# A change to a kernel

A Trainium2 kernel in raw Bass. Each change is traced through the code before it is run; then its result is given, and at the end why.

## The inputs

From the reference program:

~~~python
kernel_name = 'mk_conv_attn_hybrid_d2_conv_nhwc256_r2_bd814d'
~~~

The reference program's inputs, by name, type and shape:

~~~text
x: float32 [4, 32, 32, 128]
L0_conv_Wq: float32 [128, 128]
L0_conv_Wk: float32 [128, 128]
L0_conv_Wv: float32 [128, 128]
L0_conv_w_lr: float32 [128]
L0_conv_w_forget: float32 [128]
L0_conv_w_eta: float32 [128]
L0_conv_w1_0: float32 [128, 256]
L0_conv_w2_0: float32 [256, 128]
L0_conv_w1_1: float32 [128, 256]
L0_conv_w2_1: float32 [256, 128]
L1_attn_Wt: float32 [128, 32]
L1_attn_Wx: float32 [128, 32]
L1_attn_bh: float32 [32]
L1_attn_Wa: float32 [32, 1]
L1_attn_ba: float32 [1]
L1_ffn_Wr: float32 [128, 8]
L1_ffn_br: float32 [8]
L1_ffn_ln_g: float32 [8, 128]
L1_ffn_ln_b: float32 [8, 128]
L1_ffn_W1: float32 [8, 128, 512]
L1_ffn_b1: float32 [8, 512]
L1_ffn_W2: float32 [8, 512, 128]
L1_ffn_b2: float32 [8, 128]
~~~

## The kernel

This version passes the check below. Parts that the changes do not touch are left out, as marked.

~~~python
from contextlib import ExitStack
import concourse.bass as bass
from concourse import mybir
F32 = mybir.dt.float32
BF16 = mybir.dt.bfloat16
ALU = mybir.AluOpType
ACT = mybir.ActivationFunctionType
AX = mybir.AxisListType
B, T, C, D = 4, 32, 32, 128
S = T * C
NT = B * S // 128
DE = 256
# ... lines 13 to 15 left out
E = 8
H = 512
# ... lines 18 to 20 left out
C_ID, C_MEAN, C_GRP, C_BAND, C_EDGE, C_RANK, C_SEL = 0, 128, 256, 384, 544, 800, 808
C_ALL = C_SEL + 512
PARAMS = ("21", "11", "10", "20")
def prepare(nc, st, sb, inp, consts):
    sem = lambda name: st.enter_context(nc.semaphore(name))
# ... lines 26 to 28 left out
    with ExitStack() as ctx:
# ... lines 30 to 35 left out
        mv = ctx.enter_context(nc.sbuf_tensor("mv", [128, B, 2], F32))
# ... lines 37 to 46 left out
        load_x, load_c, load_w, load_p = sem("load_x"), sem("load_c"), sem("load_w"), sem("load_p")
# ... lines 48 to 56 left out
        with nc.Block() as block:
            @block.sync
            def _(sp):
# ... lines 60 to 63 left out
                sp.dma_start(sb["x1"][:, :, :], inp["x"].rearrange("b t c d -> (b t c) d").rearrange("(n p) d -> p n d", p=128)).then_inc(sb["load_xb"], 16)
            @block.scalar
            def _(act):
                for a, k in ((0, "L0_conv_Wq"), (128, "L0_conv_Wk"), (256, "L0_conv_Wv")):
                    act.dma_start(wcat[:, a:a + 128], inp[k]).then_inc(load_w, 16)
                for i, k in enumerate(("L0_conv_w_lr", "L0_conv_w_forget", "L0_conv_w_eta")):
                    act.dma_start(wcat[:, 384 + i:385 + i], inp[k].rearrange("(d a) -> d a", a=1)).then_inc(load_w, 16)
# ... lines 71 to 75 left out
                for g in range(T // 4):
                    act.wait_ge(xt_done, g + 1)
                    nc.scalar.copy(xf[:, 4 * g:4 * g + 4, :, :].rearrange("p t b c -> p (t b c)"), ps[g % 4][:, :]).then_inc(xf_ready, 1)
# ... lines 79 to 83 left out
                def k_turned(g):
                    act.wait_ge(qk_turned, 2 * g + 2)
                    nc.scalar.copy(sb["kf"][:, 4 * g:4 * g + 4, :].rearrange("p t n -> p (t n)"), ps[6 + g % 2][:, :]).then_inc(qk_ready, 1)
                for t in range(T):
                    act.wait_ge(proj_done, t + 1)
                    nc.scalar.copy(proj[:, t, :], ps[t % 4][:, 0:NP]).then_inc(proj_ready, 1)
# ... lines 90 to 103 left out
            def _(pe):
                cst = sb["cst"]
                ident = cst[:, C_ID:C_ID + 128]
                pe.wait_ge(load_c, 16)
                pe.wait_ge(load_x, 64)
                for t in range(T):
                    if t % 4 == 0 and t >= 16:
                        pe.wait_ge(xf_ready, t // 4 - 3)
                    i = nc.tensor.transpose(ps[(t // 4) % 4][:, 128 * (t % 4):128 * (t % 4) + 128], xs[:, t, :], ident)
# ... lines 113 to 119 left out
                pe.wait_ge(load_w, 16 * 6)
# ... lines 121 to 131 left out
                for g in range(T // 4):
# ... lines 133 to 135 left out
                    for j in range(2):
                        if g >= 2:
                            pe.wait_ge(q_copied, g - 1)
                        for i in range(4):
                            t = 4 * g + i
                            src = proj[:, t, 0:128] if j == 0 else sb["ktok"][:, t, :]
                            m = nc.tensor.transpose(ps[4 + 2 * j + g % 2][:, 128 * i:128 * i + 128], src, ident)
# ... lines 143 to 148 left out
            def _(dve):
# ... lines 150 to 157 left out
                for b in range(B):
                    i = nc.vector.bn_aggr(mv[:, b, :], bst[:, b, :, :].rearrange("p h s -> p (h s)"))
                i.then_inc(gn_chain, 1)
                dve.wait_ge(gn_chain, 2)
                nc.vector.tensor_copy(me[:, :, 0], mv[:, :, 0])
                for b in range(B):
                    i = nc.vector.scalar_tensor_tensor(out=me[:, b, 1:2], in0=mv[:, b, 0:1], scalar=mv[:, b, 0:1],
                                                       in1=mv[:, b, 1:2], op0=ALU.mult, op1=ALU.add)
# ... lines 166 to 173 left out
                nc.vector.scalar_tensor_tensor(out=gvar[:, :], in0=gvar[:, :], scalar=1e-5, in1=ge[:, :, 1],
                                               op0=ALU.add, op1=ALU.add).then_inc(gn_chain, 1)
# ... lines 176 to 181 left out
                for b in range(B):
                    nc.vector.tensor_scalar(xg[:, :, b, :], xf[:, :, b, :], grs[:, b:b + 1], gneg[:, b:b + 1],
                                            ALU.mult, ALU.add).then_inc(xg_ready, 1)
                for c in range(NCK):
                    st_ = slice(CH * c, CH * c + CH)
                    dve.wait_ge(sq_ready, c + 1)
                    nc.vector.tensor_reduce(ss[:, st_, :], squares(c).rearrange("p t (j f) -> p t j f", j=2), AX.X, ALU.add).then_inc(nrm_chain, 1)
# ... lines 189 to 197 left out
                for b in range(B):
                    nc.vector.tensor_copy(sb["coef"][:, :, b], gates[:, b, 1, :])
                    nc.vector.tensor_scalar(sb["coef"][:, :, 4 + b], gates[:, b, 0, :], -1.0, 1.0, ALU.mult, ALU.add)
# ... lines 201 to 207 left out
def learn(nc, st, sb):
    sem = lambda name: st.enter_context(nc.semaphore(name))
    with ExitStack() as ctx:
        def buf(name, shape):
            return ctx.enter_context(nc.sbuf_tensor("l_" + name, shape, F32))
# ... lines 213 to 226 left out
        def bank(name, n=1):
            return ctx.enter_context(nc.psum_tensor("lp_" + name, [128, 512 * n], F32))
# ... lines 229 to 235 left out
        wt_done, wt_ready = sem("l_wt"), sem("l_wt_ready")
# ... lines 237 to 259 left out
        def rotated(engine, forward, backward):
            forward(-1, grads=False)
            with engine.Fori(0, T - 1) as t:
# ... lines 263 to 266 left out
        with nc.Block() as block:
            @block.gpsimd
            def _(pool):
# ... lines 270 to 274 left out
                def ahead(t, k, i):
                    pool.wait_ge(em_ready, t * 3 + i)
                    pool.wait_ge(q_ready, t * 3 + i)
                    nc.gpsimd.tensor_tensor(P[k][:, :, :], P[k][:, :, :], eM[k][:, :, :], ALU.add).then_inc(p_ready, 1)
                def forward(p, grads=True, steps=True):
                    if grads:
                        ahead(p, "11", 3)
                        pool.wait_ge(q21_ready, p + 1)
                        for h in range(2):
                            pool.wait_ge(mom_ready, p * 8 + 8 + G21 + h + 1)
                            nc.gpsimd.tensor_tensor(W["21"][:, half(h), :], Q21[:, half(h), :], M["21"][:, half(h), :], ALU.add).then_inc(w_ready["21"], 1)
# ... lines 286 to 303 left out
            def _(act):
# ... lines 305 to 316 left out
                def feature(t, n, dst, width):
                    act.wait_ge(turned, t * 6 + n)
                    nc.scalar.copy(dst[:, :], ps_t[:, 0:width]).then_inc(gf_ready, 1)
                def wt(t, n, k, h):
                    act.wait_ge(wt_done, t * 6 + n + h + 1)
                    nc.scalar.copy(flat(WT[k][:, half(h), :]), wt_bank(k, h)).then_inc(wt_ready, 1)
                def masked(dst, src, ready):
                    for b in range(B):
                        i = nc.scalar.copy(dst[rows(b), b, :], src[rows(b), :])
# ... lines 326 to 332 left out
                def forward(p, grads=True, steps=True):
# ... lines 334 to 340 left out
                    nc.scalar.copy(cf[:, :], step_of(t, "coef")).then_inc(cf_in, 1)
# ... lines 342 to 352 left out
                def backward(t):
# ... lines 354 to 368 left out
                    for b in range(B):
                        i = nc.scalar.copy(km[rows(b), b, :], sb["ktok"][rows(b), bass.ds(t, 1), :].rearrange("p a n -> p (a n)"))
# ... lines 371 to 373 left out
                    nc.scalar.copy(g0c[:, :], g[0][:, :]).then_inc(g0c_ready, 1)
# ... lines 375 to 378 left out
                for k, p in (("20", ps_a), ("21", ps_t)):
                    for b in range(B):
                        i = nc.scalar.copy(W[k][:, b, :], p[:, 0:256])
# ... lines 382 to 386 left out
            def _(dve):
                def momentum(t, k, n, b):
                    dve.wait_ge(grad_done, t * 8 + n + b // 2 + 1)
                    i = nc.vector.scalar_tensor_tensor(out=M[k][:, b, :], in0=M[k][:, b, :], scalar=cf[:, b:b + 1],
                                                       in1=grad_bank(n, b // 2)[:, 256 * (b % 2):256 * (b % 2) + 256],
                                                       op0=ALU.mult, op1=ALU.add)
                    if b % 2:
                        i.then_inc(mom_ready, 1)
                def update(t, k, n, i, h):
                    dve.wait_ge(p_ready, t * 3 + i)
                    dve.wait_ge(grad_done, t * 8 + n + h + 1)
                    nc.vector.tensor_tensor(flat(W[k][:, half(h), :]), flat(P[k][:, half(h), :]), grad_bank(n, h), ALU.add).then_inc(w_ready[k], 1)
                def momentum_after(t, k, n, h):
                    nc.vector.tensor_tensor(flat(M[k][:, half(h), :]), flat(eM[k][:, half(h), :]), grad_bank(n, h), ALU.add).then_inc(mom_ready, 1)
                def slope_in(t, l):
                    dve.wait_ge(pre_ready, t * 4 + 2 * l + 2)
                    nc.vector.scalar_tensor_tensor(out=u[l][:, :], in0=aq[l][:, :], scalar=1.0, in1=ca[l][:, :],
                                                   op0=ALU.add, op1=ALU.mult).then_inc(u_ready[l], 1)
                    nc.vector.scalar_tensor_tensor(out=dd[l][:, :], in0=aq[l][:, :], scalar=1.0 / 3.0, in1=ca[l][:, :],
                                                   op0=ALU.add, op1=ALU.mult).then_inc(u_ready[l], 1)
                def slope_out(t, l):
                    dve.wait_ge(tanh_ready[l], t * 2 + 2)
                    dve.wait_ge(u_ready[l], t * 2 + 2)
                    nc.vector.scalar_tensor_tensor(out=dd[l][:, :], in0=tq[l][:, :], scalar=-1.0, in1=dd[l][:, :],
                                                   op0=ALU.add, op1=ALU.mult).then_inc(slope_ready[l], 1)
                    dve.wait_ge(slope_ready[l], t * 2 + 1)
                    nc.vector.scalar_tensor_tensor(out=gp[l][:, :], in0=th[l][:, :], scalar=0.5, in1=dd[l][:, :],
                                                   op0=ALU.mult, op1=ALU.add).then_inc(slope_ready[l], 1)
                def slope_times(t, l, p, n):
                    dve.wait_ge(slope_ready[l], t * 2 + 2)
                    dve.wait_ge(mm_done, t * 7 + n)
                    nc.vector.scalar_tensor_tensor(out=da[l][:, :], in0=gp[l][:, :], scalar=0.5, in1=p[:, 0:256],
                                                   op0=ALU.add, op1=ALU.mult).then_inc(chain, 1)
                def forward(p, grads=True, steps=True):
# ... lines 421 to 431 left out
                    if steps:
                        dve.wait_ge(mm_done, t * 7 + H1)
                        nc.vector.tensor_tensor(h1[:, :], ps_h[:, 0:128], step_of(t, "ktok"), ALU.add).then_inc(chain, 1)
                    if grads:
                        update(p, "11", G11, 3, 1)
                    if steps:
                        dve.wait_ge(chain, t * 6 + K_H1)
                        dve.wait_ge(cf_in, t + 1)
                        nc.vector.scalar_tensor_tensor(out=hv[:, :], in0=h1[:, :], scalar=cf[:, 8:9], in1=step_of(t, "vs"),
                                                       op0=ALU.mult, op1=ALU.subtract).then_inc(chain, 1)
# ... lines 442 to 449 left out
                def backward(t):
# ... lines 451 to 453 left out
                    nc.vector.scalar_tensor_tensor(out=dp[:, :], in0=ps_h[:, 0:128], scalar=cf[:, 8:9], in1=hv[:, :],
                                                   op0=ALU.mult, op1=ALU.add).then_inc(chain, 1)
# ... lines 456 to 459 left out
                    nc.vector.tensor_tensor(dh1[:, :], ps_h[:, 0:128], dp[:, :], ALU.add).then_inc(chain, 1)
# ... lines 461 to 476 left out
            def _(pe):
                ident = sb["cst"][:, C_ID:C_ID + 128]
# ... lines 479 to 490 left out
                def turn(x, width):
                    for h in range(width // 128):
                        i = nc.tensor.transpose(ps_t[:, 128 * h:128 * h + 128], x[:, 128 * h:128 * h + 128], ident)
                    i.then_inc(turned, 1)
                def turn_w(k, h):
                    for j in range(4):
                        i = nc.tensor.transpose(wt_bank(k, h)[:, 128 * j:128 * j + 128],
                                                W[k][:, 2 * h + j // 2, 128 * (j % 2):128 * (j % 2) + 128], ident)
                    i.then_inc(wt_done, 1)
# ... lines 500 to 504 left out
                def forward(p, grads=True, steps=True):
# ... lines 506 to 532 left out
                    if steps:
                        pe.wait_ge(wt_ready, t * 6 + X20 + 2)
# ... lines 535 to 549 left out
                def backward(t):
# ... lines 551 to 554 left out
                    pe.wait_ge(wt_ready, t * 6 + X21 + 2)
# ... lines 556 to 566 left out
                    pe.wait_ge(wt_ready, t * 6 + X11 + 2)
# ... lines 568 to 577 left out
                for k, p in (("20", ps_a), ("21", ps_t)):
                    for h in range(2):
                        i = nc.tensor.transpose(p[:, 128 * h:128 * h + 128], sb["first" + k][:, 128 * h:128 * h + 128], ident)
# ... lines 581 to 583 left out
def read_out(nc, st, sb, inp):
    sem = lambda name: st.enter_context(nc.semaphore(name))
    with ExitStack() as ctx:
        def buf(name, shape):
            return ctx.enter_context(nc.sbuf_tensor("r_" + name, shape, F32))
# ... lines 589 to 592 left out
        bst = buf("bst", [128, NT, 6])
        ps_a0, ps_a1 = (ctx.enter_context(nc.psum_tensor("rp_a" + n, [128, 1024], F32)) for n in "01")
        ps_h, ps_z, ps_x = (ctx.enter_context(nc.psum_tensor("rp_" + n, [128, 512], F32)) for n in "hzx")
# ... lines 596 to 600 left out
        x1_ready, st_ready, mv_ready = sem("r_x1"), sem("r_st"), sem("r_mv")
        N = B * S // 512
        order = ("10", "20", "11", "21")
        def q(n):
            return sb["qf"][:, n // 2, 16 * (n % 2):16 * (n % 2) + 16, :].rearrange("p t c -> p (t c)")
        with nc.Block() as block:
            @block.scalar
            def _(act):
                for k in range(N + 2):
                    if k < N:
                        act.wait_ge(a0_done, k + 1)
                        if k >= 2:
                            act.wait_ge(h_done, k - 1)
                        nc.scalar.activation(g0[k % 2][:, :], ps_a0[:, :], ACT.Gelu_apprx_tanh).then_inc(g0_ready, 1)
                    if k >= 2:
                        n = k - 2
                        act.wait_ge(a1_done, n + 1)
                        if n >= 2:
                            act.wait_ge(z_done, n - 1)
                        nc.scalar.activation(g1[n % 2][:, :], ps_a1[:, :], ACT.Gelu_apprx_tanh).then_inc(g1_ready, 1)
# ... lines 621 to 627 stand in the diff
                    m.then_inc(wm_turned, 1)
                for k in range(N + 4):
                    if k < N:
                        pe.wait_ge(wf_ready, 1)
                        if k >= 1:
                            pe.wait_ge(g0_ready, k)
                        for h in range(2):
# ... lines 635 to 640 stand in the diff
                        pe.wait_ge(g0_ready, n + 1)
                        if n >= 1:
                            pe.wait_ge(h_ready, n)
                        for h in range(2):
                            i = nc.tensor.matmul(ps_h[:, :], wf["20"][:, 128 * h:128 * h + 128], g0[n % 2][:, 512 * h:512 * h + 512],
                                                 start=h == 0, stop=h == 1)
                        i.then_inc(h_done, 1)
                    if 2 <= k <= N + 1:
                        n = k - 2
                        pe.wait_ge(wf_ready, 3)
                        pe.wait_ge(h_ready, n + 1)
                        if n >= 1:
                            pe.wait_ge(g1_ready, n)
                        for h in range(2):
                            i = nc.tensor.matmul(ps_a1[:, 512 * h:512 * h + 512], wf["11"][:, 128 * h:128 * h + 128], h1[n % 4][:, :],
                                                 start=True, stop=True)
                        i.then_inc(a1_done, 1)
                    if 3 <= k <= N + 2:
                        n = k - 3
# ... lines 660 to 663 left out
                        for h in range(2):
                            i = nc.tensor.matmul(ps_z[:, :], wf["21"][:, 128 * h:128 * h + 128], g1[n % 2][:, 512 * h:512 * h + 512],
                                                 start=h == 0, stop=h == 1)
                        i.then_inc(z_done, 1)
                    if 4 <= k:
# ... lines 669 to 672 left out
                        for i in range(4):
                            m = nc.tensor.transpose(ps_x[:, 128 * i:128 * i + 128], z[n % 2][:, 128 * i:128 * i + 128], ident)
                        m.then_inc(x_done, 1)
            @block.vector
            def _(dve):
                for i, k in enumerate(order):
                    w = wm.get(k, wf[k])
                    nc.vector.tensor_reduce(w[:, :], sb["w" + k][:, :, :].rearrange("p b n -> p n b"), AX.X, ALU.add).then_inc(wf_sum, 1)
                    dve.wait_ge(wf_sum, i + 1)
                    nc.vector.tensor_scalar(w[:, :], w[:, :], 1.0 / B, None, ALU.mult).then_inc(wf_ready, 1)
                    if k in wm:
                        dve.wait_ge(wm_turned, 1 if k == "20" else 2)
                        nc.vector.tensor_copy(wf[k][:, :], ps_z[:, 0:256] if k == "20" else ps_x[:, 0:256]).then_inc(wt_copied, 1)
                for k in range(1, N + 5):
                    if k <= N:
# ... lines 688 to 692 left out
                        nc.vector.tensor_tensor(h1[n % 4][:, :], ps_h[:, :], q(n), ALU.add).then_inc(h_ready, 1)
                    if 3 <= k <= N + 2:
# ... lines 695 to 699 left out
                        nc.vector.tensor_tensor(z[n % 2][:, :], ps_z[:, :], h1[n % 4][:, :], ALU.add).then_inc(z_ready, 1)
                    if 4 <= k <= N + 3:
# ... lines 702 to 704 left out
                        x1 = sb["x1"][:, 4 * n:4 * n + 4, :].rearrange("p t f -> p (t f)")
                        nc.vector.tensor_tensor(x1, ps_x[:, :], x1, ALU.add).then_inc(x1_ready, 1)
                    if 5 <= k:
                        n = k - 5
                        dve.wait_ge(x1_ready, n + 1)
                        for i in range(4):
                            m = nc.vector.bn_stats(bst[:, 4 * n + i, :], sb["x1"][:, 4 * n + i, :])
                        m.then_inc(st_ready, 1)
                        dve.wait_ge(st_ready, n + 1)
                        for i in range(4):
                            m = nc.vector.bn_aggr(sb["mv"][:, 4 * n + i, :], bst[:, 4 * n + i, :])
                        m.then_inc(mv_ready, 1)
def attend(nc, st, sb, inp):
    sem = lambda name: st.enter_context(nc.semaphore(name))
    HALF = WIN // 2
    QL, QN = WIN - 1, (WIN - 1) + S + WIN
    R = 8
    GR = WIN // 4
    SPAN = S + WIN
    NTB = S // 128
    with ExitStack() as ctx:
        def buf(name, shape):
            return ctx.enter_context(nc.sbuf_tensor("t_" + name, shape, F32))
        xl = buf("xl", [128, NT, 128])
        xlf = buf("xlf", [128, NT * 128])
# ... lines 730 to 733 left out
        hs = [buf(f"h{i}", [128, SPAN]) for i in range(R)]
# ... lines 735 to 741 left out
        std, rstd = buf("std", [128, NT]), buf("rstd", [128, NT])
        bst = buf("bst", [128, NT, 6])
# ... lines 744 to 765 left out
        def add(ns, eng, i):
# ... lines 767 to 769 left out
            nc_out = hs[i % R][:, :].rearrange("p (g i) -> p g i", i=WIN)
# ... lines 771 to 773 left out
            ns.tensor_tensor(nc_out, qv, kv, ALU.add).then_inc(sum_ready[on_pool(i)], 1)
        with nc.Block() as block:
# ... lines 776 to 791 left out
            def _(pool):
# ... lines 793 to 804 left out
                for i in range(WIN):
                    if on_pool(i):
                        add(nc.gpsimd, pool, i)
            @block.scalar
            def _(act):
                act.wait_ge(ve, 1)
                nc.scalar.activation(std[:, :], std[:, :], ACT.Sqrt).then_inc(std_ready, 1)
                for g in range(NT // 4):
                    act.wait_ge(xl_turned, g + 1)
                    nc.scalar.copy(xlf[:, 512 * g:512 * g + 512], ps[g % 2][:, :]).then_inc(xlf_ready, 1)
                act.wait_ge(cleared, 4)
                act.wait_ge(load, 16 * 7)
                for h in range(2):
# ... lines 818 to 820 left out
                    nc.scalar.copy(kp[:, HALF + 512 * h:HALF + 512 * h + 512], ps[4 + h][:, :]).then_inc(qk_ready, 1)
                for i in range(WIN):
                    act.wait_ge(sum_ready[on_pool(i)], nth(i))
                    t0 = -starts(order[i])[1]
                    nc.scalar.activation(hs[i % R][:, t0:t0 + S], hs[i % R][:, t0:t0 + S], ACT.Tanh).then_inc(tanh_ready, 1)
                act.wait_ge(e_done, GR)
                for h in range(2):
                    nc.scalar.copy(es[:, 512 * h:512 * h + 512], ps_e[:, 512 * h:512 * h + 512]).then_inc(es_ready, 1)
                act.wait_ge(soft, 3)
                nc.scalar.activation(e[:, :, :, :], e[:, :, :, :], ACT.Exp).then_inc(exp_ready, 1)
                for n in range(NTB):
# ... lines 832 to 834 left out
                    nc.scalar.copy(at1[n % 2][:, :], ps[n % 2][:, :])
                    nc.scalar.copy(at2[n % 2][:, :], ps[2 + n % 2][0:32, :]).then_inc(at_ready, 1)
            @block.tensor
            def _(pe):
                ident = sb["cst"][:, C_ID:C_ID + 128]
                for g in range(NT // 4):
# ... lines 841 to 843 left out
                    for i in range(4):
                        m = nc.tensor.transpose(ps[g % 2][:, 128 * i:128 * i + 128], xl[:, 4 * g + i, :], ident)
                    m.then_inc(xl_turned, 1)
                pe.wait_ge(load, 16 * 7)
                pe.wait_ge(xlf_ready, NT // 4)
# ... lines 849 to 855 left out
                for r in range(GR):
                    pe.wait_ge(tanh_ready, 4 * r + 4)
                    for h in range(2):
                        for g in range(4):
                            i = 4 * r + g
                            t0 = -starts(order[i])[1] + 512 * h
                            m = nc.tensor.matmul(ps_e[32 * g:32 * g + 32, 512 * h:512 * h + 512], wag[:, r, :],
                                                 hs[i % R][:, t0:t0 + 512], start=r == 0, stop=r == GR - 1)
                    m.then_inc(e_done, 1)
                pe.wait_ge(es_ready, 2)
                for n in range(NTB):
                    m = nc.tensor.transpose(ps_e[:, 128 * n:128 * n + 128], es[:, 128 * n:128 * n + 128], ident)
# ... lines 868 to 870 left out
                for k in range(NTB + 1):
                    if k < NTB:
# ... lines 873 to 876 left out
                        for b in range(B):
                            nc.tensor.transpose(ps[n % 2][:, 128 * b:128 * b + 128], am[n % 2][:, b, 0:128], ident)
                        for b in range(B):
                            m = nc.tensor.transpose(ps[2 + n % 2][0:32, 128 * b:128 * b + 128], am[n % 2][:, b, 128:160], ident)
# ... lines 881 to 893 left out
            def _(dve):
                mv = sb["mv"]
                nc.vector.tensor_scalar(std[:, :], mv[:, :, 1], 1e-5, None, ALU.add).then_inc(ve, 1)
# ... lines 897 to 899 left out
                for n in range(NT):
                    nc.vector.tensor_scalar(xl[:, n, :], sb["x1"][:, n, :], mv[:, n, 0:1], rstd[:, n:n + 1],
                                            ALU.subtract, ALU.mult).then_inc(xl_ready, 1)
                dve.wait_ge(qk_ready, 2)
                for i in range(WIN):
                    if not on_pool(i):
                        add(nc.vector, dve, i)
# ... lines 907 to 909 left out
                for b in range(B):
                    m = nc.vector.scalar_tensor_tensor(out=e[:, :, b, :], in0=pe_[:, :, b, :], scalar=ba[:, 0:1], in1=edge,
                                                       op0=ALU.add, op1=ALU.add)
# ... lines 913 to 918 left out
                nc.vector.tensor_tensor(er, er, bc, ALU.subtract).then_inc(soft, 1)
                dve.wait_ge(exp_ready, 1)
                nc.vector.tensor_reduce(mx[:, :], er, AX.X, ALU.add).then_inc(soft, 1)
# ... lines 922 to 927 left out
                x1v = sb["x1"][:, :, :].rearrange("p (b n) f -> p b n f", b=B)
                for k in range(NTB + 3):
# ... lines 930 to 936 left out
                    if 2 <= k < NTB + 2:
                        n = k - 2
                        dve.wait_ge(v_done, n + 1)
                        nc.vector.tensor_tensor(x1v[:, :, n, :], ps[4 + n % 2][:, :].rearrange("p (b f) -> p b f", b=B),
                                                x1v[:, :, n, :], ALU.add).then_inc(x2_ready, 1)
                    if k >= 3:
                        n = k - 3
                        dve.wait_ge(x2_ready, n + 1)
                        for b in range(B):
                            m = nc.vector.bn_stats(bst[:, NTB * b + n, :], sb["x1"][:, NTB * b + n, :])
                        m.then_inc(st_ready, 1)
                        dve.wait_ge(st_ready, n + 1)
                        for b in range(B):
                            m = nc.vector.bn_aggr(mv[:, NTB * b + n, :], bst[:, NTB * b + n, :])
                        m.then_inc(mv_ready, 1)
                dve.wait_ge(mv_ready, NTB)
def experts(nc, st, sb, inp, out):
    sem = lambda name: st.enter_context(nc.semaphore(name))
    NH = H // 128
    with ExitStack() as ctx:
        def buf(name, shape, dt=F32):
            return ctx.enter_context(nc.sbuf_tensor("f_" + name, shape, dt))
# ... lines 959 to 965 stand in the diff
        m1, mk = buf("m1", [128, NT]), buf("mk", [128, NT])
# ... lines 967 to 972 stand in the diff
        w1g = [buf(f"w1g{i}", [128, H]) for i in range(2)]
        w1s, w2s = [split(f"w1s{i}", [128, H]) for i in range(2)], [split(f"w2s{i}", [128, NH, 128]) for i in range(2)]
        xs = split("xs", [128, NT * 128])
        hs = [split(f"hs{i}", [128, NH, 512]) for i in range(2)]
        w2 = [buf(f"w2{i}", [128, NH, 128]) for i in range(2)]
        hb = [buf(f"hb{i}", [128, NH]) for i in range(2)]
        hh = [buf(f"hh{i}", [128, NH, 512]) for i in range(2)]
        PRODUCTS = ((0, 0), (0, 1), (1, 0))
        ps_h = [ctx.enter_context(nc.psum_tensor(f"fp_h{i}", [128, 512], F32)) for i in range(4)]
        ps_y = [ctx.enter_context(nc.psum_tensor(f"fp_y{i}", [128, 512], F32)) for i in range(2)]
        ps_r, ps_b = (ctx.enter_context(nc.psum_tensor("fp_" + n, [128, 512], F32)) for n in "rb")
        x_hi, x_lo, w_hi, w_lo, h_hi, h_lo = (sem("f_" + n) for n in ("xhi", "xlo", "whi", "wlo", "hhi", "hlo"))
        load, load_w, stored = sem("f_load"), [sem("f_lw0"), sem("f_lw1")], sem("f_out")
        nrm, sq1 = sem("f_nrm"), sem("f_sq")
        xn_ready, xn_turned, xnf_ready = sem("f_xn"), sem("f_turn"), sem("f_xnf")
        lg_done, rt, ex_ready = sem("f_lg"), sem("f_rt"), sem("f_ex")
# ... lines 989 to 998 stand in the diff
                sp.dma_start(wr[:, :], inp["L1_ffn_Wr"]).then_inc(load, 16)
                sp.dma_start(br[:, :], inp["L1_ffn_br"].partition_broadcast(128)).then_inc(load, 16)
                sp.dma_start(b2[:, :], inp["L1_ffn_b2"]).then_inc(load, 16)
                sp.dma_start(rowp[0:E, :], inp["L1_ffn_ln_g"]).then_inc(load, 16)
                sp.dma_start(rowp[E:2 * E, :], inp["L1_ffn_ln_b"]).then_inc(load, 16)
                sp.dma_start(rowp[2 * E:NROW, :], inp["L1_ffn_b1"].rearrange("e (h p) -> (e h) p", p=128)).then_inc(load, 16)
                for e in range(E):
                    if e >= 2:
                        sp.wait_ge(w_lo, 2 * (e - 1))
                        sp.wait_ge(hb_done, e - 1)
                    sp.dma_start(w1[e % 2][:, :], inp["L1_ffn_W1"][e]).then_inc(load_w[e % 2], 16)
                    sp.dma_start(w2[e % 2][:, :, :], inp["L1_ffn_W2"][e].rearrange("(h p) d -> p h d", p=128)).then_inc(load_w[e % 2], 16)
                ov = out.rearrange("b t c d -> (b t c) d").rearrange("(n p) d -> p n d", p=128)
                for n in range(NCH):
                    sp.wait_ge(y_used, 4 * (NN - NCH + n + 1))
                    sp.dma_start(ov[:, 4 * n:4 * n + 4, :], sb["x1"][:, 4 * n:4 * n + 4, :]).then_inc(stored, 16)
                sp.wait_ge(stored, 16 * NCH)
            @block.scalar
            def _(act):
                act.wait_ge(nrm, 1)
                nc.scalar.activation(std[:, :], std[:, :], ACT.Sqrt).then_inc(sq1, 1)
                act.wait_ge(nrm, 5)
                nc.scalar.activation(s2[:, :], v2[:, :], ACT.Sqrt).then_inc(sq1, 1)
                for g in range(NT // 4):
                    act.wait_ge(xn_turned, g + 1)
# ... lines 1024 to 1036 stand in the diff
                    if n >= 2:
                        act.wait_ge(y_done, n - 1)
                    for a in range(2):
# ... lines 1040 to 1048 stand in the diff
                    pool.wait_ge(w_ready, e + 1)
                    pool.wait_ge(load_w[e % 2], 32 * (e // 2 + 1))
                    if e >= 2:
                        pool.wait_ge(y_done, NCH * (e - 1))
                    for i, (w, ws) in enumerate(((w1g, w1s), (w2, w2s))):
                        w, (hi, lo) = w[e % 2], ws[e % 2]
                        w, hi, lo = (x[(slice(None),) * (2 + i)] for x in (w, hi, lo))
# ... lines 1056 to 1061 stand in the diff
                pe.wait_ge(load, 96)
                nc.tensor.transpose(ps_b[:, 0:NROW], rowp[:, :], ident[0:NROW, 0:NROW]).then_inc(col_done, 1)
                for g in range(NT // 4 + 1):
                    if g < NT // 4:
                        if g >= 2:
# ... lines 1067 to 1108 stand in the diff
                            if n >= 1:
                                pe.wait_ge(h_ready, NH * (n - 1) + h + 1)
                            for i, (a, c) in enumerate(PRODUCTS):
# ... lines 1112 to 1125 stand in the diff
                            for h in range(NH):
                                for j, (a, c) in enumerate(PRODUCTS):
# ... lines 1128 to 1133 stand in the diff
                def prepare_w(e):
                    if e >= 2:
                        dve.wait_ge(w_lo, 2 * (e - 1))
                    dve.wait_ge(load_w[e % 2], 32 * (e // 2 + 1))
# ... lines 1138 to 1144 stand in the diff
                dve.wait_ge(nrm, 2)
                nc.vector.tensor_tensor(v2[:, :], r1[:, :], r1[:, :], ALU.mult).then_inc(nrm, 1)
                dve.wait_ge(nrm, 3)
                nc.vector.tensor_tensor(v2[:, :], v2[:, :], mv[:, :, 1], ALU.mult).then_inc(nrm, 1)
                dve.wait_ge(nrm, 4)
                nc.vector.tensor_scalar(v2[:, :], v2[:, :], 1e-5, None, ALU.add).then_inc(nrm, 1)
                dve.wait_ge(sq1, 2)
                nc.vector.reciprocal(r12[:, :], s2[:, :]).then_inc(nrm, 1)
                dve.wait_ge(nrm, 6)
# ... lines 1154 to 1166 stand in the diff
                dve.wait_ge(col_ready, 1)
                prepare_w(0)
                for g in range(NT // 4):
# ... lines 1170 to 1175 stand in the diff
                    i.then_inc(rt, 1)
                    dve.wait_ge(rt, step[0])
                def per_tile(v):
                    return v.rearrange("p (n a) -> p n a", a=1).to_broadcast([128, NT, E])
                def per_expert(v):
                    return v.rearrange("p (a e) -> p a e", a=1).to_broadcast([128, NT, E])
# ... lines 1182 to 1188 stand in the diff
                link(nc.vector.tensor_tensor(key[:, :, :], key[:, :, :], rank, ALU.mult))
                link(nc.vector.tensor_reduce(mk[:, :], key[:, :, :], AX.X, ALU.max))
                link(nc.vector.tensor_tensor(sel[:, :, :], key[:, :, :], per_tile(mk[:, :]), ALU.is_ge))
                link(nc.vector.scalar_tensor_tensor(out=lg2[:, :, :], in0=sel[:, :, :], scalar=-3.0e38, in1=lg[:, :, :],
                                                    op0=ALU.mult, op1=ALU.add))
                link(nc.vector.tensor_reduce(mk[:, :], lg2[:, :, :], AX.X, ALU.max))
                link(nc.vector.tensor_tensor(key[:, :, :], lg2[:, :, :], per_tile(mk[:, :]), ALU.is_ge))
                link(nc.vector.tensor_tensor(key[:, :, :], key[:, :, :], rank, ALU.mult))
                link(nc.vector.tensor_tensor(ex[:, :, :], lg[:, :, :], per_tile(m1[:, :]), ALU.subtract))
                link(nc.vector.tensor_reduce(mk[:, :], key[:, :, :], AX.X, ALU.max))
                link(nc.vector.tensor_tensor(key[:, :, :], key[:, :, :], per_tile(mk[:, :]), ALU.is_ge))
                link(nc.vector.tensor_tensor(sel[:, :, :], sel[:, :, :], key[:, :, :], ALU.add))
                dve.wait_ge(ex_ready, 1)
                nc.vector.tensor_tensor(ex[:, :, :], ex[:, :, :], sel[:, :, :], ALU.mult).then_inc(shares, 1)
                dve.wait_ge(shares, 1)
                nc.vector.tensor_reduce(m1[:, :], ex[:, :, :], AX.X, ALU.add).then_inc(shares, 1)
                dve.wait_ge(shares, 2)
# ... lines 1206 to 1215 stand in the diff
                            dve.wait_ge(h_hi, 2 * k + a + 1)
                            nc.vector.tensor_tensor(hs[k % 2][1][:, 2 * a:2 * a + 2, :], hh[k % 2][:, 2 * a:2 * a + 2, :],
                                                    hs[k % 2][0][:, 2 * a:2 * a + 2, :], ALU.subtract).then_inc(h_lo, 1)
                    if k == 0:
                        continue
                    n = k - 1
# ... lines 1222 to 1232 stand in the diff
                    for i in range(4):
                        j = 4 * (n % NCH) + i
                        nc.vector.scalar_tensor_tensor(out=sb["x1"][:, j, :], in0=ps_y[n % 2][:, 128 * i:128 * i + 128],
                                                       scalar=sel[:, j, e:e + 1], in1=sb["x1"][:, j, :],
                                                       op0=ALU.mult, op1=ALU.add).then_inc(y_used, 1)
def build(nc, inp, consts, out, stop=None, dbg=None):
    with ExitStack() as st:
        sb = {}
        def alloc(name, shape, dt=F32, stack=st):
            sb[name] = stack.enter_context(nc.sbuf_tensor("s_" + name, shape, dt))
        alloc("cst", [128, C_ALL])
        alloc("x1", [128, NT, 128])
        alloc("mv", [128, NT, 2])
        sb["load_xb"] = st.enter_context(nc.semaphore("load_xb"))
        mem = st.enter_context(ExitStack())
        alloc("qf", [128, B, T, C], stack=mem)
        for k in ("10", "20", "11", "21"):
            alloc("w" + k, [128, B, 256], stack=mem)
            alloc("first" + k, [128, 256], stack=mem)
# ... lines 1252 to 1279 left out
def shape_constants():
# ... lines 1281 to 1292 left out
    c[:, C_RANK:C_RANK + E] = E - np.arange(E)
# ... lines 1294 to 1314 left out
~~~

## The check

Each version is built for the chip and then run in the instruction-level simulator with its race detector on. The run must end, and the outputs must be finite and agree with the reference within bounds. A version can fail by a data race, a semaphore race, a deadlock, NaN or inf, wrong values, a read of memory that it has not written, or a refusal by the build. The simulator fills memory that was never written with NaN and refuses most reads of bytes that still belong to an earlier tile.

## Change 1, to the kernel above

~~~diff
--- before.py
+++ after.py
@@ -621,7 +621,7 @@
             @block.tensor
             def _(pe):
                 ident = sb["cst"][:, C_ID:C_ID + 128]
-                for i, k, p in ((2, "20", ps_z), (4, "21", ps_x)):
+                def turn_mean(i, k, p):
                     pe.wait_ge(wf_ready, i)
                     for h in range(2):
                         m = nc.tensor.transpose(p[:, 128 * h:128 * h + 128], wm[k][:, 128 * h:128 * h + 128], ident)
@@ -635,6 +635,10 @@
                             i = nc.tensor.matmul(ps_a0[:, 512 * h:512 * h + 512], wf["10"][:, 128 * h:128 * h + 128], q(k),
                                                  start=True, stop=True)
                         i.then_inc(a0_done, 1)
+                    if k == 0:
+                        turn_mean(2, "20", ps_z)
+                    if k == 1:
+                        turn_mean(4, "21", ps_x)
                     if 1 <= k <= N:
                         n = k - 1
                         pe.wait_ge(wt_copied, 1)
@@ -959,7 +963,7 @@
         def split(name, shape):
             return [buf(name + part, shape, BF16) for part in ("_hi", "_lo")]
         std, r1, v2, s2, r12 = (buf(n, [128, NT]) for n in ("std", "r1", "v2", "s2", "r12"))
-        xn = buf("xn", [128, 4, 128])
+        xn = buf("xn", [128, 8, 128])
         xnf = buf("xnf", [128, NT * 128])
         wr, br = buf("wr", [128, E]), buf("br", [128, E])
         lg, key, sel, ex, lg2 = (buf(n, [128, NT, E]) for n in ("lg", "key", "sel", "ex", "lg2"))
@@ -967,6 +971,7 @@
         wt8 = buf("wt8", [E, NT * 128])
         b2 = buf("b2", [E, 128])
         NROW = 2 * E + E * NH
+        HB = NT * E
         rowp, colp = buf("rowp", [NROW, 128]), buf("colp", [128, NROW])
         lng, lnb, b1t = colp[:, 0:E], colp[:, E:2 * E], colp[:, 2 * E:NROW].rearrange("p (e h) -> p e h", h=NH)
         w1 = [buf(f"w1{i}", [128, H]) for i in range(2)]
@@ -989,10 +994,15 @@
         wt_done, wt_ready, bt_done, bt_used = sem("f_wt"), sem("f_wtr"), sem("f_bt"), sem("f_btu")
         w_ready, hb_done, hb_ready = sem("f_w"), sem("f_hbd"), sem("f_hb")
         h_done, h_ready, y_done, y_used = sem("f_h"), sem("f_hr"), sem("f_y"), sem("f_yu")
-        col_done, col_ready, lg_copied = sem("f_cold"), sem("f_col"), sem("f_lgc")
-        xn_used, shares = sem("f_xnu"), sem("f_shares")
+        col_done, col_ready = sem("f_cold"), sem("f_col")
+        shares, h_lo_first = sem("f_shares"), sem("f_hlo0")
         NCH = S * B // 512
         NN = E * NCH
+        def split_done(engine, n):
+            if n == 0:
+                engine.wait_ge(h_lo_first, 2)
+            else:
+                engine.wait_ge(h_lo, 2 * n)
         with nc.Block() as block:
             @block.sync
             def _(sp):
@@ -1024,13 +1034,11 @@
                     nc.scalar.copy(xnf[:, 512 * g:512 * g + 512], ps_y[g % 2][:, :]).then_inc(xnf_ready, 1)
                     act.wait_ge(xnf_ready, g + 1)
                     nc.scalar.copy(xs[0][:, 512 * g:512 * g + 512], xnf[:, 512 * g:512 * g + 512]).then_inc(x_hi, 1)
-                act.wait_ge(rt, 12)
-                nc.scalar.activation(ex[:, :, :], ex[:, :, :], ACT.Exp).then_inc(ex_ready, 1)
                 for n in range(NN):
                     e = n // NCH
                     act.wait_ge(hb_ready, e + 1)
                     if n >= 2:
-                        act.wait_ge(h_lo, 2 * (n - 1))
+                        split_done(act, n - 2)
                     for h in range(NH):
                         act.wait_ge(h_done, NH * n + h + 1)
                         nc.scalar.activation(hh[n % 2][:, h, :], ps_h[h][:, :], ACT.Gelu, bias=hb[e % 2][:, h:h + 1]).then_inc(h_ready, 1)
@@ -1040,9 +1048,12 @@
                         act.wait_ge(h_ready, NH * n + 2 * a + 2)
                         nc.scalar.copy(hs[n % 2][0][:, 2 * a:2 * a + 2, :], hh[n % 2][:, 2 * a:2 * a + 2, :]).then_inc(h_hi, 1)
                     if n == 0:
-                        for g in range(NT // 4):
-                            act.wait_ge(wt_done, g + 1)
-                            nc.scalar.copy(wt8[:, 512 * g:512 * g + 512], ps_y[g % 2][0:E, :]).then_inc(wt_ready, 1)
+                        act.wait_ge(rt, 12)
+                        nc.scalar.activation(ex[:, :, :], ex[:, :, :], ACT.Exp).then_inc(ex_ready, 1)
+                    if 1 < n <= NT // 4 + 1:
+                        g = n - 2
+                        act.wait_ge(wt_done, g + 1)
+                        nc.scalar.copy(wt8[:, 512 * g:512 * g + 512], ps_r[0:E, :]).then_inc(wt_ready, 1)
             @block.gpsimd
             def _(pool):
                 for e in range(E):
@@ -1056,6 +1067,11 @@
                         nc.gpsimd.tensor_copy(hi, w).then_inc(w_hi, 1)
                         pool.wait_ge(w_hi, 2 * e + i + 1)
                         nc.gpsimd.tensor_tensor(lo, w, hi, ALU.subtract).then_inc(w_lo, 1)
+                    if e == 0:
+                        for a in range(2):
+                            pool.wait_ge(h_hi, a + 1)
+                            nc.gpsimd.tensor_tensor(hs[0][1][:, 2 * a:2 * a + 2, :], hh[0][:, 2 * a:2 * a + 2, :],
+                                                    hs[0][0][:, 2 * a:2 * a + 2, :], ALU.subtract).then_inc(h_lo_first, 1)
             @block.tensor
             def _(pe):
                 ident = sb["cst"][:, C_ID:C_ID + 128]
@@ -1067,42 +1083,43 @@
                             pe.wait_ge(xnf_ready, g - 1)
                         for i in range(4):
                             pe.wait_ge(xn_ready, 4 * g + i + 1)
-                            m = nc.tensor.transpose(ps_y[g % 2][:, 128 * i:128 * i + 128], xn[:, i, :], ident)
-                            m.then_inc(xn_used, 1) if i < 3 else m.then_inc(xn_turned, 1)
+                            m = nc.tensor.transpose(ps_y[g % 2][:, 128 * i:128 * i + 128], xn[:, 4 * (g % 2) + i, :], ident)
+                        m.then_inc(xn_turned, 1)
                     if g >= 1:
                         pe.wait_ge(xnf_ready, g)
                         for n in range(4 * g - 4, 4 * g):
                             m = nc.tensor.matmul(ps_r[:, E * n:E * n + E], xnf[:, 128 * n:128 * n + 128], wr[:, :], start=True, stop=True)
                 m.then_inc(lg_done, 1)
-                def turn_weights():
+                def hidden_bias(e):
+                    pe.wait_ge(load_w[e % 2], 32 * (e // 2 + 1))
+                    pe.wait_ge(col_ready, 1)
+                    for h in range(NH):
+                        m = nc.tensor.matmul(ps_r[:, HB + h:HB + h + 1], w1[e % 2][:, 128 * h:128 * h + 128], lnb[:, e:e + 1], start=True, stop=True)
+                    m.then_inc(hb_done, 1)
+                def turn_weights(g):
                     pe.wait_ge(rt, 16)
-                    for g in range(NT // 4):
-                        if g >= 2:
-                            pe.wait_ge(wt_ready, g - 1)
-                        for i in range(4):
-                            m = nc.tensor.transpose(ps_y[g % 2][0:E, 128 * i:128 * i + 128], sel[:, 4 * g + i, :], ident)
-                        m.then_inc(wt_done, 1)
+                    if g >= 1:
+                        pe.wait_ge(wt_ready, g)
+                    for i in range(4):
+                        m = nc.tensor.transpose(ps_r[0:E, 128 * i:128 * i + 128], sel[:, 4 * g + i, :], ident)
+                    m.then_inc(wt_done, 1)
                 def output_bias(g):
-                    pe.wait_ge(wt_ready, NT // 4)
+                    pe.wait_ge(wt_ready, g + 1)
                     if g >= 1:
                         pe.wait_ge(bt_used, g)
                     for i in range(4):
                         n = 4 * g + i
                         m = nc.tensor.matmul(ps_b[:, 128 * i:128 * i + 128], wt8[:, 128 * n:128 * n + 128], b2[:, :], start=True, stop=True)
                     m.then_inc(bt_done, 1)
-                pe.wait_ge(lg_copied, 1)
+                hidden_bias(0)
                 for k in range(NN + 1):
                     if k < NN:
                         n, e = k, k // NCH
-                        if n % NCH == 0:
-                            pe.wait_ge(load_w[e % 2], 32 * (e // 2 + 1))
-                            pe.wait_ge(col_ready, 1)
-                            if e >= 1:
-                                pe.wait_ge(hb_ready, e)
-                            for h in range(NH):
-                                m = nc.tensor.matmul(ps_r[:, h:h + 1], w1[e % 2][:, 128 * h:128 * h + 128], lnb[:, e:e + 1], start=True, stop=True)
-                            m.then_inc(hb_done, 1)
-                            pe.wait_ge(w_lo, 2 * e + 1)
+                        if n % NCH == 0 and e >= 1:
+                            pe.wait_ge(hb_ready, e)
+                            pe.wait_ge(wt_ready, min(NT // 4, NCH * e - 1))
+                            hidden_bias(e)
+                        pe.wait_ge(w_lo, 2 * e + 1)
                         if e == 0:
                             pe.wait_ge(x_lo, n + 1)
                         for h in range(NH):
@@ -1112,14 +1129,10 @@
                                 m = nc.tensor.matmul(ps_h[h][:, :], w1s[e % 2][a][:, 128 * h:128 * h + 128],
                                                      xs[c][:, 512 * (n % NCH):512 * (n % NCH) + 512], start=i == 0, stop=i == 2)
                             m.then_inc(h_done, 1)
-                    if k == 0:
-                        turn_weights()
-                    if 1 <= k <= NT // 4:
-                        output_bias(k - 1)
                     if k >= 1:
                         n, e = k - 1, (k - 1) // NCH
                         pe.wait_ge(w_lo, 2 * e + 2)
-                        pe.wait_ge(h_lo, 2 * (n + 1))
+                        split_done(pe, n)
                         if n >= 2:
                             pe.wait_ge(y_used, 4 * (n - 1))
                         for i in range(4):
@@ -1128,6 +1141,11 @@
                                     m = nc.tensor.matmul(ps_y[n % 2][:, 128 * i:128 * i + 128], hs[n % 2][a][:, h, 128 * i:128 * i + 128],
                                                          w2s[e % 2][c][:, h, :], start=(h, j) == (0, 0), stop=(h, j) == (NH - 1, 2))
                         m.then_inc(y_done, 1)
+                    if 2 <= k < NT // 4 + 2:
+                        output_bias(k - 2)
+                    if 1 <= k <= NT // 4:
+                        pe.wait_ge(hb_ready, k // NCH + 1)
+                        turn_weights(k - 1)
             @block.vector
             def _(dve):
                 mv = sb["mv"]
@@ -1138,7 +1156,7 @@
                     nc.vector.tensor_scalar(w1g[e % 2][:, :], w1[e % 2][:, :], lng[:, e:e + 1], None, ALU.mult).then_inc(w_ready, 1)
                 def prepare_b(e):
                     dve.wait_ge(hb_done, e + 1)
-                    nc.vector.tensor_tensor(hb[e % 2][:, :], ps_r[:, 0:NH], b1t[:, e, :], ALU.add).then_inc(hb_ready, 1)
+                    nc.vector.tensor_tensor(hb[e % 2][:, :], ps_r[:, HB:HB + NH], b1t[:, e, :], ALU.add).then_inc(hb_ready, 1)
                 nc.vector.tensor_scalar(std[:, :], mv[:, :, 1], 1e-5, None, ALU.add).then_inc(nrm, 1)
                 dve.wait_ge(sq1, 1)
                 nc.vector.reciprocal(r1[:, :], std[:, :]).then_inc(nrm, 1)
@@ -1154,13 +1172,9 @@
                 nc.vector.tensor_tensor(r12[:, :], r12[:, :], r1[:, :], ALU.mult).then_inc(nrm, 1)
                 dve.wait_ge(nrm, 7)
                 for n in range(NT):
-                    if n >= 4:
-                        g, i = (n - 4) // 4, (n - 4) % 4
-                        if i < 3:
-                            dve.wait_ge(xn_used, 3 * g + i + 1)
-                        else:
-                            dve.wait_ge(xn_turned, g + 1)
-                    nc.vector.tensor_scalar(xn[:, n % 4, :], sb["x1"][:, n, :], mv[:, n, 0:1], r12[:, n:n + 1],
+                    if n >= 8 and n % 4 == 0:
+                        dve.wait_ge(xn_turned, (n - 8) // 4 + 1)
+                    nc.vector.tensor_scalar(xn[:, n % 8, :], sb["x1"][:, n, :], mv[:, n, 0:1], r12[:, n:n + 1],
                                             ALU.subtract, ALU.mult).then_inc(xn_ready, 1)
                 dve.wait_ge(col_done, 1)
                 nc.vector.tensor_copy(colp[:, :], ps_b[:, 0:NROW]).then_inc(col_ready, 1)
@@ -1170,6 +1184,7 @@
                     dve.wait_ge(x_hi, g + 1)
                     nc.vector.tensor_tensor(xs[1][:, 512 * g:512 * g + 512], xnf[:, 512 * g:512 * g + 512],
                                             xs[0][:, 512 * g:512 * g + 512], ALU.subtract).then_inc(x_lo, 1)
+                prepare_b(0)
                 step = [0]
                 def link(i):
                     step[0] += 1
@@ -1182,7 +1197,6 @@
                 rank = per_expert(sb["cst"][:, C_RANK:C_RANK + E])
                 dve.wait_ge(lg_done, 1)
                 link(nc.vector.tensor_tensor(lg[:, :, :], ps_r[:, 0:NT * E].rearrange("p (n e) -> p n e", e=E), per_tile(s2[:, :]), ALU.mult))
-                dve.sem_inc(lg_copied, 1)
                 link(nc.vector.tensor_tensor(lg[:, :, :], lg[:, :, :], per_expert(br[:, :]), ALU.add))
                 link(nc.vector.tensor_reduce(m1[:, :], lg[:, :, :], AX.X, ALU.max))
                 link(nc.vector.tensor_tensor(key[:, :, :], lg[:, :, :], per_tile(m1[:, :]), ALU.is_ge))
@@ -1206,10 +1220,11 @@
                 nc.vector.reciprocal(m1[:, :], m1[:, :]).then_inc(shares, 1)
                 dve.wait_ge(shares, 3)
                 nc.vector.tensor_tensor(sel[:, :, :], ex[:, :, :], per_tile(m1[:, :]), ALU.mult).then_inc(rt, 1)
+                dve.wait_ge(rt, 16)
                 for k in range(NN + 1):
-                    if k % NCH == 0 and k < NN:
+                    if k % NCH == 0 and 0 < k < NN:
                         prepare_b(k // NCH)
-                    if k < NN:
+                    if 0 < k < NN:
                         if k >= 2:
                             dve.wait_ge(y_done, k - 1)
                         for a in range(2):
@@ -1222,11 +1237,14 @@
                     e = n // NCH
                     if n % NCH == 1 and e + 1 < E:
                         prepare_w(e + 1)
-                    if n < NT // 4:
-                        dve.wait_ge(bt_done, n + 1)
-                        x = sb["x1"][:, 4 * n:4 * n + 4, :].rearrange("p n f -> p (n f)")
+                    if 2 <= n < NT // 4 + 2:
+                        g = n - 2
+                        dve.wait_ge(bt_done, g + 1)
+                        dve.wait_ge(y_used, 4 * g + 4)
+                        x = sb["x1"][:, 4 * g:4 * g + 4, :].rearrange("p n f -> p (n f)")
                         nc.vector.tensor_tensor(x, ps_b[:, :], x, ALU.add).then_inc(bt_used, 1)
-                        dve.wait_ge(bt_used, n + 1)
+                    if NCH <= n < 2 * NCH:
+                        dve.wait_ge(bt_used, n - NCH + 1)
                     dve.wait_ge(y_done, n + 1)
                     if n >= NCH:
                         dve.wait_ge(y_used, 4 * (n - NCH + 1))
~~~

### Trace

**1. Diff, hunk by hunk.**
- read_out PE: the two transposes of `wm` become `turn_mean`, called at k=0 (`ps_z`) and k=1 (`ps_x`). Semaphores: `wf_ready`, `wm_turned`.
- `xn` grows from 4 to 8 tiles. `HB = NT * E` = 256.
- `lg_copied` and `xn_used` go; `h_lo_first` and `split_done` arrive.
- ACT: Exp moves to the end of n=0. The `wt8` copies are spread over n=2..9 and read `ps_r[0:E]`.
- Pool: makes the low split of block 0 and increments `h_lo_first`.
- PE: `xn` is indexed by `4 * (g % 2) + i`. `hidden_bias(e)` writes `ps_r` columns 256..259. `turn_weights(g)` writes `ps_r[0:E, 0:512]` one group per k. `output_bias` moves to k-2. New waits on `wt_ready` and `hb_ready`.
- DVE: `prepare_b` reads at HB, with call 0 made early. The `xn` waits, the split from k=1, and the bias addition at n-2 all change.

Constants: NT=32, NT//4=8, NCH=4096/512=8, NN=64, NH=4, E=8.

**2. read_out.** DVE brings `wf_ready` to 1, then 2, and then waits `wm_turned` 1. PE at k=0 needs `wf_ready` 1, issues the a0 matmuls, then `turn_mean(2, ...)` needs 2 and gives `wm_turned` 1. DVE copies (`wt_copied` 1) and reaches `wf_ready` 4. At k=1 PE first waits `g0_ready` 1, which ACT gives from `a0_done` 1, and then turns "21". The k=1 use of `wf["20"]` still sits behind `pe.wait_ge(wt_copied, 1)`. Lines 660 to 663, before the first use of `wf["21"]`, are left out. No cycle shows here.

**3. xn with 8 slots.** Tile 8 overwrites slot 0. DVE waits `xn_turned` (8-8)//4+1 = 1, and PE increments it on the fourth transpose of group 0. Tile 28 waits for 6, so group 5 (tiles 20..23, slots 4..7) has been read. PE group 7 reads slots 4..7, which hold tiles 28..31. The Trainium skill's TensorE page states that matmuls complete in program order, so one increment on the last transpose covers all four. The extra 2 KiB per partition is small beside an expert phase of roughly 130 KiB.

**4. ps_r before the loop.** Logits occupy columns 0..255, and `hidden_bias(0)` occupies 256..259 of the same 2 KiB bank. Could `start=True` damage the logits? The skill's PSUM page says the flag clears the bits, not the data. Could DVE read the bank while PE writes it? `prepare_b(0)` comes before the logit read and waits `hb_done` 1, and PE writes `ps_r` next only behind `pe.wait_ge(rt, 16)`. That access is ordered.

**5. Exp moved.** Counting links: lg 1, +br 2, m1 3, key 4, key*rank 5, mk 6, sel 7, lg2 8, mk 9, key 10, key*rank 11, ex 12. So `act.wait_ge(rt, 12)` still names the write of `ex`. ACT n=0 needs `hb_ready` 1 and `h_done` 1..4, both available without `rt` 16. DVE then gets `ex_ready` and brings `rt` to 16.

**6. Low split of block 0.** Pool makes w_lo=2, then waits `h_hi` 1 and 2, which ACT gives at n=0. Operands are SBUF only, legal for Pool. PE waits `h_lo_first` 2 through `split_done(pe, 0)`. DVE's increments begin at k=1, so `h_lo` is 2n after block n, matching `engine.wait_ge(h_lo, 2 * n)`. ACT n=2 waits `h_lo_first` before rewriting `hh[0]`, and n=3 waits `h_lo` 2. DVE k=2 rewrites `hs[0][1]` only after `y_done` 1.

**7. First trips of the new interleave.**
- PE k=1: h(1), y(0), `turn_weights(0)`, giving wt_done=1.
- PE k=2: h(2), y(1), `output_bias(0)` needing `wt_ready` 1. ACT n=2 needs h_done 12 and y_done 1, both present, and copies g=0, giving wt_ready=1. Then `turn_weights(1)`.
- PE k=3: `output_bias(1)` needs `wt_ready` 2 (ACT n=3) and `bt_used` 1 (DVE k=3, n=2, needing `bt_done` 1 and `y_used` 4). All are supplied by instructions already issued.

**8. Trip k=7.** `output_bias(5)` needs `wt_ready` 6. ACT n=7 copies g=7-2=5 and makes exactly 6. It needs `hb_ready` 1, `h_done` 32, `wt_done` 6 (from k=6) and `y_done` 6, all given. `turn_weights(6)` waits `wt_ready` 6 and makes wt_done=7. PE moves on to k=8.

**9. Trip k=8.** Does the new expert's first trip close a loop? Here n=8, e=1, and PE executes, in order:
- `pe.wait_ge(hb_ready, e)` → 1, met.
- `pe.wait_ge(wt_ready, min(NT // 4, NCH * e - 1))` → min(8, 7) = 7.
- `hidden_bias(e)`, only then incrementing `hb_done` to 2.

The only increment of `wt_ready` is ACT's copy with `g = n - 2`. The seventh increment is g=6, at the tail of ACT n=8. After n=7 the value is 6.

ACT n=8 opens with `e = n // NCH` = 1 and `act.wait_ge(hb_ready, e + 1)` → 2. The sole source of `hb_ready` 2 is `prepare_b(1)` on DVE at k=8, behind `dve.wait_ge(hb_done, e + 1)` → 2. That value comes from `hidden_bias(1)`, which stands behind the PE wait in question.

The cycle is: PE waits for ACT's seventh copy, ACT for DVE's `hb_ready` 2, and DVE for PE's `hb_done` 2.

**10. Can any order avoid it?** All three waits stand in program order on their queues and each value has one source. ACT's copy cannot come before its own n=8 wait. ACT's dependence on `hb_ready` 2 precedes copy 6. No timing alters this.

**11. Remaining places.** `output_bias` and `turn_weights` for g=7 come at k=9 and k=8, past the stall. In `ps_r`, `turn_weights(g)` waits `wt_ready` g, so ACT's read of the previous group is over. `ps_b` is free at `output_bias(0)`, since `hidden_bias(0)` waited `col_ready`. The bias addition for x1 group g waits `y_used` 4g+4, after that group's block-0 updates. No race is found before k=8.

**12. Weighing.** The forecast is a certain three-engine deadlock at the second expert: `wt_ready` stays at 6 where 7 is awaited, while `hb_ready` stays at 1 and `hb_done` at 1. The earlier accesses traced are ordered by semaphores, so the hang should be met first.

Verdict before the run: it deadlocks (chance of passing: 2 in 100).

### Result

The version deadlocked.

~~~text
DeadlockException: Deadlock detected!
simulate(): machine quiescent with 6 timeline(s) still parked — deadlock:
  Core 0: PE waits for ACT, ACT waits for DVE, DVE waits for PE.
  The program has branches, so an instruction said to be still to come may never run.
  Core 0: PE is stuck at I-4468 (EventSemaphore, just before kernel.py:1097): f_wtr (Sem222) is 6 and must be >= 7. ACT I-2863 (TensorCopy, kernel.py:1056) would add 1, but comes 8 instructions after I-2849, where ACT is stuck; 1 more instruction would add to it.
  Core 0: ACT is stuck at I-2849 (EventSemaphore, just before kernel.py:1044): f_hb (Sem227) is 1 and must be >= 2. DVE I-8603 (TensorTensor, kernel.py:1159) would add 1, but DVE is stuck at it; 6 more instructions would add to it.
  Core 0: DVE is stuck at I-8603 (TensorTensor, kernel.py:1159): f_hbd (Sem226) is 1 and must be >= 2. PE I-4472 (Matmult, kernel.py:1097) would add 1, but comes 4 instructions after I-4468, where PE is stuck; 6 more instructions would add to it.
  Core 0: SP is stuck at I-2644 (DMACopy, kernel.py:1019): f_hbd (Sem226) is 1 and must be >= 2. PE I-4472 (Matmult, kernel.py:1097) would add 1, but comes 4 instructions after I-4468, where PE is stuck; 6 more instructions would add to it.
  Core 0: PL is stuck at I-3715 (EventSemaphore, just before kernel.py:1067): f_w (Sem225) is 2 and must be >= 3. DVE I-8639 (TensorScalarPtr, kernel.py:1156) would add 1, but comes 24 instructions after I-8603, where DVE is stuck; 5 more instructions would add to it.
~~~

## Trying a fix

Step 9 found this cycle: PE at `f_wtr` 6 of 7, ACT at `f_hb` 1 of 2, DVE at `f_hbd` 1 of 2. The copies must precede ACT's `hb_ready` wait; PE's `wt_ready` wait must stay, because `ps_r` columns 256..259 overlap the turned weights.

~~~diff
--- before.py
+++ after.py
@@ -1037,4 +1037,8 @@
                 for n in range(NN):
                     e = n // NCH
+                    if 1 < n <= NT // 4 + 1:
+                        g = n - 2
+                        act.wait_ge(wt_done, g + 1)
+                        nc.scalar.copy(wt8[:, 512 * g:512 * g + 512], ps_r[0:E, :]).then_inc(wt_ready, 1)
                     act.wait_ge(hb_ready, e + 1)
                     if n >= 2:
@@ -1051,8 +1055,4 @@
                         act.wait_ge(rt, 12)
                         nc.scalar.activation(ex[:, :, :], ex[:, :, :], ACT.Exp).then_inc(ex_ready, 1)
-                    if 1 < n <= NT // 4 + 1:
-                        g = n - 2
-                        act.wait_ge(wt_done, g + 1)
-                        nc.scalar.copy(wt8[:, 512 * g:512 * g + 512], ps_r[0:E, :]).then_inc(wt_ready, 1)
             @block.gpsimd
             def _(pool):
~~~

At n=8 ACT needs only `wt_done` 7, made by PE at k=7, so `wt_ready` reaches 7 before `hidden_bias(1)`. At n=9 it needs `wt_done` 8 from k=8, whose `bt_used` 6 comes from DVE k=8 and ACT n=8, both free of ACT n=9. `turn_weights(7)` still waits `hb_ready` 2, so `ps_r` stays ordered. The remaining risk is a race in left-out lines or after the old stall; it looks small. Chance of passing: 90 in 100.

The patched version passed the check.

The pass confirms that the cycle is gone and that no later fault shows in the simulator, the patched version not having been run on a chip. It is a cure. "The copies must precede ACT's `hb_ready` wait" is too wide: only copy g=6 had to be moved ahead of the n=8 wait for 2. ACT now makes copy n - 2 ahead of block n's Gelu work; the wait for `wt_done` asks no more of PE than that work does, since PE's block n already follows `turn_weights(n - 2)`.

## Why change 1 failed

The deciding rule comes from the code: waits in program order on several queues form a cycle that no timing opens when, for each, the increment that would meet it stands behind the next wait. Before the change, ACT made all eight copies at the tail of n=0, ahead of its first wait for the second expert, and PE waited for all eight at k=1, in `output_bias(0)`; the matmuls that are now in `hidden_bias` had no wait on `wt_ready` of their own. A chip would hang too (not run), since the Trainium skill's page on debugging hangs lists an unsatisfiable set of waits as a cause.

The trace in hindsight. Step 9 decided it by setting the value awaited at the new expert's first trip against the copies ACT can have made by then. Step 8's counts after k=7 and step 5's twelve links hold. Step 11 names the updates before the bias addition wrongly: they are expert 0's updates of group g, made in block g, not in block 0; the count 4g+4 is right. The failing run got as far as the second expert. The patched version's pass shows that the simulator objects to none of the accesses traced in steps 2 to 7 and 11; that says nothing about the chip. Step 2 left the first use of `wf["21"]` to lines 660 to 663, which are left out; the simulator pass bears on it.

To carry over. When work is spread over the trips of loops on several engines, count at each outer boundary (here the first block of the next expert) what the producer has incremented before its first wait that leads back to the consumer, and compare it with the value the consumer awaits there.
